# A change to a kernel

A Trainium2 kernel in raw Bass. Each change is traced through the code before it is run; then its result is given, and at the end why.

## The inputs

From the reference program:

~~~python
kernel_name = 'mk_perceiver_d1_seqx_r8_d3f6a2'
~~~

The reference program's inputs, by name, type and shape:

~~~text
x: float32 [1, 128, 512]
ctx_4096: float32 [1, 2048, 512]
mask_BxSxS2_ff0: float32 [1, 128, 2048]
L0_xattn_wq: float32 [512, 4096]
L0_xattn_wk: float32 [512, 1024]
L0_xattn_wv: float32 [512, 1024]
L0_xattn_wo: float32 [4096, 512]
L0_attn_in_proj_w: float32 [18560, 512]
L0_attn_conv_w: float32 [10240, 1, 4]
L0_attn_conv_b: float32 [10240]
L0_attn_dt_bias: float32 [128]
L0_attn_A_log: float32 [128]
L0_attn_D: float32 [128]
L0_attn_norm_weight: float32 [8192]
L0_attn_out_proj_w: float32 [512, 8192]
L0_ffn_weight_quantized: int32 [131072]
L0_ffn_weight_scales: float32 [512, 32]
L0_ffn_weight_zero_points: int32 [512, 32]
L0_ffn_bias: float32 [512]
~~~

## The kernel

This version passes the check below. Parts that the changes do not touch are left out, as marked.

~~~python
from contextlib import ExitStack
import numpy as np
import concourse.bass as bass
from concourse import mybir
F32 = mybir.dt.float32
F32R = mybir.dt.float32r
I32 = mybir.dt.int32
ALU = mybir.AluOpType
ACT = mybir.ActivationFunctionType
X_AXIS = mybir.AxisListType.X
P = 128
DM = 512
KC = DM // P
# ... lines 14 to 19 left out
INTER = 8192
CH = INTER // 512
# ... lines 22 to 26 left out
BCC = 4
XT_TILES = INTER // P + 4 * BCC
NG = 8
QG = 32
PAIRS = (slice(0, KC // 2), slice(KC // 2, KC))
HALVES = (slice(0, DM // 2), slice(DM // 2, DM))
# ... lines 33 to 36 left out
def at_least(eng, sem, count):
    if not isinstance(count, int) or count > 0:
        eng.wait_ge(sem, count)
def keep_wait_apart(eng):
    eng.nop(nofuse=True)
def build(nc, x, mask, ctx_t, rope_k_cos, rope_k_sin, rope_q_cos, rope_q_sin, wk, wv, wq, wo, w_dt, w_bc,
          w_hs, w_gate, w_out, conv_w, conv_b, dt_bias, a_log, d_skip, norm_w, q_packed, q_scale, q_zero,
          q_bias, out):
    with ExitStack() as whole:
        def sb(name, shape, dt=F32, scope=whole):
            return scope.enter_context(nc.sbuf_tensor(name, shape, dt))
        xres = sb("xres", [P, DM])
        for_q = ExitStack()
        qx_lo = sb("qx_lo", [P, KC, P], F32R, for_q)
        qx_hi = sb("qx_hi", [P, KC, P], F32R, for_q)
        for_q.close()
        xn = sb("xn", [P, DM])
        bias_bc = sb("bias_bc", [P, DM])
# ... lines 55 to 65 left out
        attn = ExitStack()
# ... lines 67 to 77 left out
        third = ExitStack()
# ... lines 79 to 82 left out
        third.close()
        diagonal = ExitStack()
        diag_hi = sb("diag_hi", [P, HG, P], F32R, diagonal)
        diagonal.close()
# ... lines 87 to 93 left out
        arriving = ExitStack()
        wk_raw = sb("wk_raw", [P, KC, DH], F32, arriving)
        wv_raw = sb("wv_raw", [P, KC, DH], F32, arriving)
        wqo_raw = sb("wqo_raw", [P, KC, 512], F32, arriving)
        arriving.close()
# ... lines 99 to 111 left out
        stage = ExitStack()
        ctx_raw = sb("ctx_raw", [P, KB, KC, 512], F32, stage)
        stage.close()
        output = ExitStack()
        sb("probs_of_three", [P, HG - 1, SK], F32, output)
        attn_hi = sb("attn_hi", [P, HG, P], F32R, output)
        attn_lo = sb("attn_lo", [P, HG, P], F32R, output)
        output.close()
        turned = ExitStack()
        probs_r = sb("probs_r", [P, HG, SK], F32R, turned)
        diag_lo = probs_r[:, :, 0:P]
        turned.close()
        probs = sb("probs", [P, HG, SK], F32, attn)
        attn.close()
# ... lines 126 to 135 stand in the diff
        cb = sb("cb", [P, XT_TILES], F32, mam)
        nw = sb("nw", [P, INTER // P], F32, mam)
        d_bc = sb("d_bc", [P, MH], F32, mam)
        dtb_bc = sb("dtb_bc", [P, MH], F32, mam)
        alog_bc = sb("alog_bc", [P, MH], F32, mam)
        scale_sb = sb("scale_sb", [P, KC, QG], F32, mam)
        zero_sb = sb("zero_sb", [P, KC, QG], I32, mam)
        packed = sb("packed", [P, KC, DM // 2], I32, mam)
        after_decay = ExitStack()
        digits = sb("digits", [P, KC, DM // 2, 2], I32, after_decay)
        weights = sb("weights", [P, KC, DM], F32, after_decay)
        wT = sb("wT", [P, KC, DM], F32, after_decay)
        after_decay.close()
        decay = sb("decay", [P, MH, P], F32, mam)
        pre = ExitStack()
        bc_acc = sb("bc_acc", [P, 4 * BCC, P], F32, pre)
# ... lines 152 to 158 stand in the diff
        dt_x = sb("dt_x", [P, MH], F32, mam)
        dt_t = sb("dt_t", [P, 4, MH], F32, mam)
        dt = sb("dt", [P, MH], F32, mam)
        a_dt = sb("a_dt", [P, MH], F32, mam)
        x_dt = sb("x_dt", [P, 2, HC, PH], F32, mam)
        x_skip = sb("x_skip", [P, 2, 512], F32, mam)
        gate = sb("gate", [P, 2, 512], F32, mam)
        y = sb("y", [P, 2, 512], F32, mam)
        conv = sb("conv", [P, 2, 4, P], F32, mam)
        hsT = sb("hsT", [P, 2, 4, P], F32, mam)
        pre = ExitStack()
        steps_hi = sb("steps_hi", [P, HC, P], F32R, pre)
        steps_lo = sb("steps_lo", [P, HC, P], F32R, pre)
# ... lines 172 to 179 stand in the diff
        square_sum = sb("square_sum", [P, 2], F32, mam)
        ms = sb("ms", [P, 1], F32, mam)
        ms_eps = sb("ms_eps", [P, 1], F32, mam)
        group_scale = sb("group_scale", [P, 1], F32, mam)
        mam.close()
        bank = [whole.enter_context(nc.psum_tensor(f"bank{i}", [P, 512], F32)) for i in range(8)]
        ring_a = bank[0:4]
        ring_b = bank[4:6]
        pv_bank, oq_bank = bank[6], bank[7]
        dt_bank = bank[1]
        bc_bank = [bank[0], bank[2], bank[3], bank[4]]
        segsum_bank = [bank[5], bank[6], bank[7], bank[1]]
        def ygT_bank(t, last_chunk):
            return bank[3] if last_chunk and t >= 2 else bank[5]
        names = """consts_ready below_ready ones_r_ready below_r_ready x_in mask_in tables_in bias_in wk_in wv_in
            wq_in wo_in out_stored xres_half_added norm_stats norm_agg norm_eps norm_rstd xn_ready xnT_mm xnT_ready
            qx_hi_ready qx_lo_ready first_wq_hi first_wq_lo wq_hi_ready wq_lo_ready wo_hi_ready wo_lo_ready
            attn_hi_ready attn_lo_ready ctx_hi_ready ctx_lo_ready wk_hi_ready wk_lo_ready wv_hi_ready wv_lo_ready
            kproj_ready krope_mul krope_add k_hi_ready k_lo_ready qproj_ready qrope_mul qrope_add qT_mm qT_hi_ready
            qT_lo_ready vproj_ready v_copied vT_mm v_hi_ready v_lo_ready scores_ready scores_masked neg_max_ready
            probs_ready pT_mm pt_hi_ready pt_lo_ready pv_ready inv_sum_ready inv_hi_ready inv_lo_ready diag_ready
            bcast_mm bcast_ready attn_out_ready oproj_ready res_added small_in dequant_in dt_in gate_in0 gate_in1
            hs_in0 hs_in1 wout_in0 wout_in1 dt_mm dt_step dt_act neg_a a_dt_ready bc_mm bc_tap bc_tap_added bc_conv
# ... lines 203 to 209 stand in the diff
        first_ctx_in = [whole.enter_context(nc.semaphore(f"first_ctx_in{i}")) for i in range(2)]
        ctx_in = [whole.enter_context(nc.semaphore(f"ctx_in{b}")) for b in range(KB)]
        rope_k_in = [whole.enter_context(nc.semaphore(f"rope_k_in{b}")) for b in range(KB)]
        gate_in, hs_in, wout_in = ([s[f"{n}{i}"] for i in range(2)] for n in ("gate_in", "hs_in", "wout_in"))
        block = whole.enter_context(nc.Block())
        @block.sync
        def _(sp):
            sp.dma_start(xres[:, :], x).then_inc(s["x_in"], 16)
            sp.dma_start(wk_raw[:, :, :], wk[0]).then_inc(s["wk_in"], 16)
# ... lines 219 to 224 left out
            for i, two in enumerate(PAIRS):
# ... lines 226 to 258 left out
            for i in range(BCC):
                ring, sem = (w_gate_sb, gate_in) if i < 2 else (w_out_sb, wout_in)
# ... lines 261 to 263 left out
            for dst, src in ((dtb_bc, dt_bias), (alog_bc, a_log), (d_bc, d_skip)):
                sp.dma_start(dst[:, :], src.partition_broadcast(P)).then_inc(s["small_in"], 16)
            sp.dma_start(cw[:, :, :], conv_w).then_inc(s["small_in"], 16)
            sp.dma_start(cb[:, :], conv_b).then_inc(s["small_in"], 16)
            sp.dma_start(nw[:, :], norm_w).then_inc(s["small_in"], 16)
# ... lines 269 to 277 left out
            for i in range(2):
                sp.wait_ge(s["bc_mm"], i + 3)
                sp.dma_start(w_out_sb[:, i, :, :], w_out[i]).then_inc(wout_in[i], 16)
            def refill(n, i, hs, gate, out_w):
# ... lines 282 to 288 left out
                if out_w:
                    sp.wait_ge(s["out_mm"], c)
                    sp.dma_start(w_out_sb[:, 1 - i, :, :], w_out[c + 1]).then_inc(wout_in[1 - i], 16)
# ... lines 292 to 295 left out
            with sp.Fori(1, CH // 2 - 2) as n:
                refill(n, 0, True, True, True)
                refill(n, 1, True, True, True)
            refill(CH // 2 - 2, 0, True, True, True)
            refill(CH // 2 - 2, 1, False, True, True)
            refill(CH // 2 - 1, 0, False, False, True)
            for i, cols in enumerate(HALVES):
                sp.wait_ge(s["ffn_added"], i + 1)
                sp.dma_start(out[:, cols], xres[:, cols]).then_inc(s["out_stored"], 16)
            sp.wait_ge(s["out_stored"], 32)
        @block.tensor
        def _(pe):
            def pairs(dst, left_hi, left_lo, right_hi, right_lo, first, last):
                pe.matmul(dst, left_hi, right_hi, start=first, stop=False)
                pe.matmul(dst, left_hi, right_lo, start=False, stop=False)
                return pe.matmul(dst, left_lo, right_hi, start=False, stop=last)
# ... lines 312 to 316 left out
            def first_head(g):
                return isinstance(g, int) and g == 0
            def project_k_block(g, b):
# ... lines 320 to 323 left out
                for c in range(KC):
                    if first_head(g):
                        pe.wait_ge(s["ctx_lo_ready"], 2 * b + c // 2 + 1 if b < 2 else b + 3)
                    last = pairs(ring_a[b][:, :], wk_hi[:, c, :], wk_lo[:, c, :],
# ... lines 328 to 330 left out
            def project_q(g):
                if first_head(g):
                    pe.wait_ge(s["qx_lo_ready"], 1)
                for c in range(KC):
# ... lines 335 to 338 left out
                    last = pairs(oq_bank[:, :], qx_hi[:, c, :], qx_lo[:, c, :], wqo_hi[:, c, :], wqo_lo[:, c, :],
# ... lines 340 to 356 left out
            def project_v_block(g, b):
# ... lines 358 to 360 left out
                for c in range(KC):
                    last = pairs(ring_a[b][:, :], wv_hi[:, c, :], wv_lo[:, c, :],
# ... lines 363 to 378 left out
            def scores(g):
                pe.wait_ge(s["qT_lo_ready"], g + 1)
                for h in range(HG):
                    for b in range(KB):
# ... lines 383 to 388 left out
                        pairs(ring_a[b][:, :], qT_hi[:, h, :], qT_lo[:, h, :], k_hi[:, b * 512:(b + 1) * 512],
# ... lines 390 to 404 left out
            def attend(g, last_head):
                for t in range(KT + 2):
# ... lines 407 to 412 left out
                    if t == sum_steps(last_head)[2]:
                        if first_head(g) or not isinstance(g, int):
# ... lines 415 to 422 left out
                    if t >= 2:
                        j = t - 2
                        pe.wait_ge(s["pt_lo_ready"], KT * g + j + 1)
                        last = pairs(pv_bank[:, :], v_hi[:, j, :], v_lo[:, j, :], pt_hi[j % 3], pt_lo[j % 3],
                                     j == 0, j == KT - 1)
                last.then_inc(s["pv_ready"], 1)
            def project_out(g):
                pe.wait_ge(s["wo_lo_ready"], g + 1)
                pe.wait_ge(s["attn_lo_ready"], g + 1)
                for h in range(HG):
                    last = pairs(oq_bank[:, :], attn_hi[:, h, :], attn_lo[:, h, :], wqo_hi[:, h, :], wqo_lo[:, h, :],
# ... lines 434 to 462 left out
            for dst, cols in zip((oq_bank, bank[0]), HALVES):
                for h in range(HG):
                    pe.wait_ge(s["attn_lo_ready"], G + h // 2)
                    last = pairs(dst[:, 0:DM // 2], attn_hi[:, h, :], attn_lo[:, h, :], wqo_hi[:, h, cols],
                                 wqo_lo[:, h, cols], h == 0, h == HG - 1)
# ... lines 468 to 474 left out
            def project_transposed(dst, w, done):
                for t in range(4):
                    for c in range(KC):
                        last = pe.matmul(dst[:, t * P:(t + 1) * P], w[:, c, t * P:(t + 1) * P], xnT[:, c, :],
                                         start=c == 0, stop=c == KC - 1)
                last.then_inc(done, 1)
            for i in range(BCC):
                ring, sem = (w_gate_sb, gate_in) if i < 2 else (w_out_sb, wout_in)
                pe.wait_ge(sem[i % 2], 16)
                project_transposed(bc_bank[i], ring[:, i % 2, :, :], s["bc_mm"])
            def segment_sums(n):
                for j in range(2):
                    at_least(pe, s["decay_ready"], 4 * n + j - 3)
# ... lines 488 to 495 left out
                for j in range(2):
                    at_least(pe, s["decay_ready"], 4 * n + j - 1)
# ... lines 498 to 500 left out
                              start=True, stop=True).then_inc(s["odd_mm"], 1)
            pe.wait_ge(s["below_r_ready"], 1)
            segment_sums(0)
            with pe.Fori(1, CH // 2) as n:
                segment_sums(n)
            def hs_step(n, i):
                pe.wait_ge(hs_in[i], 16 * n + 16)
                if not (isinstance(n, int) and n == 0):
# ... lines 509 to 536 stand in the diff
                if not last_chunk and not (isinstance(n, int) and n == 0):
                    hs_step(n + i, 1 - i)
                pe.wait_ge(s["hs_act"], c + 1)
                at_least(pe, s["x_ready"], c)
                for t in range(4):
                    last = pe.transpose(bank[3][:, t * P:(t + 1) * P], hsT[:, i, t, :], ident[:, :])
                last.then_inc(s["hsT_mm"], 1)
                if first:
                    pe.wait_ge(s["xnT_lo_ready"], 1)
                    pe.wait_ge(s["first_gate_lo"], 2)
                else:
                    pe.wait_ge(s["gate_lo_ready"], c)
                at_least(pe, s["gate_act"], c)
                for k in range(KC):
                    last = pairs(bank[2][:, :], xnT_hi[:, k, :], xnT_lo[:, k, :], w_gate_hi[:, k, :],
# ... lines 552 to 554 left out
                pe.wait_ge(s["m_ready"], c + 1)
                at_least(pe, s["y_sum"], c)
                for h in range(HC):
                    last = pe.matmul(bank[4][:, h * PH:(h + 1) * PH], m_t[:, i, h, :], x_dt[:, i, h, :],
                                     start=True, stop=True)
                last.then_inc(s["y_mm"], 1)
                if not first:
                    out_step(n + i - 1, 1 - i)
                else:
# ... lines 564 to 570 stand in the diff
                last.then_inc(s["ygT_mm"], 1)
            pe.wait_ge(s["bc_tap"], 4)
            pe.wait_ge(s["bc_conv"], 4)
            hs_step(0, 0)
            pe.wait_ge(s["decay_ready"], 2 * CH)
            hs_step(0, 1)
            pe.wait_ge(s["bc_act_ready"], BCC)
            pe.wait_ge(s["decay_ready"], 2 * CH)
            for g in range(G):
                last = pe.matmul(bank[5 + g // 4][:, (g % 4) * P:(g % 4 + 1) * P], bc_act[:, g, :], bc_act[:, 8 + g, :],
                                 start=True, stop=True)
            last.then_inc(s["g_mm"], 1)
# ... lines 583 to 585 left out
            with pe.Fori(1, CH // 2 - 1) as n:
                chunk_step(n, 0, False, False)
                chunk_step(n, 1, False, False)
            chunk_step(CH // 2 - 1, 0, False, False)
            chunk_step(CH // 2 - 1, 1, False, True)
            out_step(CH // 2 - 1, 1)
            def transpose_weights(c):
                for o in range(KC):
                    last = pe.transpose(bank[1 + c][:, o * P:(o + 1) * P], weights[:, o, c * P:(c + 1) * P],
# ... lines 595 to 603 left out
            for dst, cols in zip((bank[5], bank[0]), HALVES):
                for c in range(KC):
                    pe.wait_ge(s["wT_ready"], c + 1)
                    last = pe.matmul(dst[:, 0:DM // 2], xnT[:, c, :], wT[:, c, cols], start=c == 0, stop=c == KC - 1)
                last.then_inc(s["ffn_mm"], 1)
        @block.scalar
        def _(act):
            def wq_high(g):
                act.wait_ge(s["wq_in"], 16 * (g + 1))
                act.activation(wqo_hi[:, :, :], wqo_raw[:, :, :], ACT.Copy).then_inc(s["wq_hi_ready"], 1)
            def wo_high(g):
                act.wait_ge(s["wo_in"], 16 * (g + 1))
                act.activation(wqo_hi[:, :, :], wqo_raw[:, :, :], ACT.Copy).then_inc(s["wo_hi_ready"], 1)
            def attn_high(g):
                act.wait_ge(s["attn_out_ready"], g + 1)
                act.activation(attn_hi[:, :, :].rearrange("p h t -> p (h t)"), probs[:, 1, 0:512], ACT.Copy)\
                    .then_inc(s["attn_hi_ready"], 1)
            def q_high(g):
                act.wait_ge(s["qT_mm"], g + 1)
                act.activation(qT_hi[:, :, :].rearrange("p h t -> p (h t)"), ring_b[0][:, :], ACT.Copy)\
                    .then_inc(s["qT_hi_ready"], 1)
            def k_high(g, b):
                act.wait_ge(s["krope_add"], KB * g + b + 1)
                act.activation(k_hi[:, b * 512:(b + 1) * 512], rope_a[:, (b + 1) % 2, :], ACT.Copy)\
# ... lines 628 to 635 left out
            def v_copy(g, b):
# ... lines 637 to 640 left out
                act.activation(rope_b[:, b % 2, :], ring_a[b][:, :], ACT.Copy).then_inc(s["v_copied"], 1)
            def v_high(g, b):
                act.wait_ge(s["vT_mm"], KB * g + b + 1)
                act.activation(v_hi[:, 4 * b:4 * b + 4, :].rearrange("p t d -> p (t d)"), ring_b[b % 2][:, :],
                               ACT.Copy).then_inc(s["v_hi_ready"], 1)
            def v_rest(g):
                for b in range(KB - 1):
                    v_high(g, b)
                    if b == 0 and not (isinstance(g, int) and g == 0):
# ... lines 650 to 664 left out
            def pt_high(g, last_head):
                for t in range(KT):
# ... lines 667 to 671 left out
                    act.activation(pt_hi[t % 3], ring_b[(t + 1) % 2][:, :], ACT.Copy).then_inc(s["pt_hi_ready"], 1)
                    if t == sum_steps(last_head)[3]:
                        act.wait_ge(s["bcast_mm"], g + 1)
                        act.activation(probs[:, 2, 0:512], oq_bank[:, :], ACT.Copy).then_inc(s["bcast_ready"], 1)
                if not last_head:
                    v_copy(g + 1, 1)
            def ctx_high(b, pieces=slice(0, KC)):
                act.activation(ctx_hi[:, pieces, b * 512:(b + 1) * 512], ctx_raw[:, b, pieces, :], ACT.Copy)\
                    .then_inc(s["ctx_hi_ready"], 1)
            act.wait_ge(first_ctx_in[0], 16)
            ctx_high(0, PAIRS[0])
            act.wait_ge(s["xnT_mm"], 1)
            act.activation(qx_hi[:, :, :].rearrange("p c t -> p (c t)"), oq_bank[:, :], ACT.Copy)\
                .then_inc(s["qx_hi_ready"], 1)
            act.wait_ge(first_ctx_in[1], 16)
            ctx_high(0, PAIRS[1])
            act.wait_ge(s["wq_in"], 16)
            for two, done in zip(PAIRS, (s["first_wq_hi"], s["wq_hi_ready"])):
                act.activation(wqo_hi[:, two, :], wqo_raw[:, two, :], ACT.Copy).then_inc(done, 1)
            act.wait_ge(ctx_in[1], 16)
            ctx_high(1, PAIRS[0])
            ctx_high(1, PAIRS[1])
# ... lines 694 to 717 left out
            for i in range(2):
                act.wait_ge(s["attn_out_ready"], G + i)
                act.activation(attn_hi[:, 2 * i:2 * i + 2, :].rearrange("p h t -> p (h t)"),
                               probs[:, 1, 256 * i:256 * (i + 1)], ACT.Copy).then_inc(s["attn_hi_ready"], 1)
            act.wait_ge(s["xnT_mm"], 2)
            act.activation(xnT[:, :, :].rearrange("p c t -> p (c t)"), oq_bank[:, :], ACT.Copy)\
                .then_inc(s["xnT_ready"], 1)
            act.wait_ge(s["xnT_ready"], 1)
            act.activation(xnT_hi[:, :, :], xnT[:, :, :], ACT.Copy).then_inc(s["xnT_hi_ready"], 1)
# ... lines 727 to 732 left out
            for i in range(BCC):
                act.wait_ge(s["bc_mm"], i + 1)
                for t in range(4):
                    tile = 4 * i + t
                    act.activation(bc_acc[:, tile, :], bc_bank[i][:, t * P:(t + 1) * P], ACT.Identity,
                                   bias=cb[:, INTER // P + tile:INTER // P + tile + 1],
                                   scale=cw[:, INTER // P + tile, 3:4]).then_inc(s["bc_tap"], 1)
            def decays(n):
                for i in range(2):
                    for j in range(2):
                        act.wait_ge(s["odd_mm" if i else "even_mm"], 2 * n + j + 1)
                        act.activation(
                            decay[:, bass.ds(16 * n + 8 * i + 4 * j, 4), :].rearrange("p h l -> p (h l)"),
                            segsum_bank[2 * i + j][:, :], ACT.Exp).then_inc(s["decay_ready"], 1)
            decays(0)
            with act.Fori(1, CH // 2) as n:
                decays(n)
            for i in range(BCC):
                act.wait_ge(s["bc_conv"], 4 * (i + 1))
                act.activation(bc_act[:, 4 * i:4 * i + 4, :].rearrange("p t l -> p (t l)"),
                               bc_acc[:, 4 * i:4 * i + 4, :].rearrange("p t l -> p (t l)"), ACT.Silu)\
                    .then_inc(s["bc_act_ready"], 1)
# ... lines 755 to 768 stand in the diff
                if not (isinstance(n, int) and n == 0):
                    act.wait_ge(s["hs_act"], c - 1)
                for t in range(4):
                    act.activation(conv[:, i, t, :], bank[i][:, t * P:(t + 1) * P], ACT.Identity,
                                   bias=cb[:, bass.ds(4 * c + t, 1)],
                                   scale=cw[:, bass.ds(4 * c + t, 1), 3:4].rearrange("p a b -> p (a b)"))\
                        .then_inc(s["hs_tap"], 1)
            def silu_step(n, i):
                c = 2 * n + i
                act.wait_ge(s["hs_conv"], 12 * (c + 1))
                if not (isinstance(n, int) and n == 0):
# ... lines 780 to 782 left out
            def chunk_act(n, i, last_chunk):
                c = 2 * n + i
                if not last_chunk:
                    tap_step(n + i, 1 - i)
                act.wait_ge(s["gate_mm"], c + 1)
                if not (isinstance(n, int) and n == 0):
                    act.wait_ge(s["y_gated"], c - 1)
                act.activation(gate[:, i, :], bank[2][:, :], ACT.Silu).then_inc(s["gate_act"], 1)
# ... lines 791 to 797 stand in the diff
                if not (isinstance(n, int) and n == 0 and i == 0):
                    act.wait_ge(s["square_ready"], c)
# ... lines 800 to 809 stand in the diff
            silu_step(0, 0)
            chunk_act(0, 0, False)
            chunk_act(0, 1, False)
            with act.Fori(1, CH // 2 - 1) as n:
                chunk_act(n, 0, False)
                chunk_act(n, 1, False)
            chunk_act(CH // 2 - 1, 0, False)
            chunk_act(CH // 2 - 1, 1, True)
            for c in range(KC):
                if c == 2:
                    act.wait_ge(s["xnT_mm"], 3)
                    act.activation(xnT[:, :, :].rearrange("p c t -> p (c t)"), oq_bank[:, :], ACT.Copy)\
                        .then_inc(s["xnT_ready"], 1)
                act.wait_ge(s["wT_mm"], c + 1)
                act.activation(wT[:, c, :], bank[1 + c][:, :], ACT.Copy).then_inc(s["wT_ready"], 1)
        @block.vector
        def _(dve):
# ... lines 827 to 830 left out
            def layer_norm(n):
# ... lines 832 to 834 left out
                dve.tensor_scalar(xn[:, :], xres[:, :], mean_var[:, 0:1], rstd[:, 0:1], ALU.subtract, ALU.mult)\
                    .then_inc(s["xn_ready"], 1)
            def k_rotate(g, b):
                blk, slot = slice(b * 512, (b + 1) * 512), (b + 1) % 2
                dve.wait_ge(s["kproj_ready"], KB * g + b + 1)
                if b == 0 and not (isinstance(g, int) and g == 0):
# ... lines 841 to 846 left out
                dve.tensor_tensor(rope_a[:, slot, :], ring_a[b][:, :], cos_k[:, blk], ALU.mult)
                dve.tensor_tensor(rope_b[0:64, slot, :], ring_a[b][64:128, :], sin_k[64:128, blk], ALU.mult)
                dve.tensor_tensor(rope_b[64:128, slot, :], ring_a[b][0:64, :], sin_k[0:64, blk], ALU.mult)\
# ... lines 850 to 853 left out
            def q_rotate(g):
# ... lines 855 to 859 left out
                dve.tensor_tensor(rope_a[:, 0, :].rearrange("p (h d) -> p h d", d=DH // 2),
                                  oq_bank[:, :].rearrange("p (h d) -> p h d", d=DH // 2), cos, ALU.mult)
                dve.scalar_tensor_tensor(qb[:, :, 0, :], q[:, :, 1, :], -1.0, sin, ALU.mult, ALU.mult)
                dve.tensor_tensor(qb[:, :, 1, :], q[:, :, 0, :], sin, ALU.mult).then_inc(s["qrope_mul"], 1)
# ... lines 864 to 866 left out
            def q_low(g):
                dve.wait_ge(s["qT_hi_ready"], g + 1)
                dve.tensor_tensor(qT_lo[:, :, :].rearrange("p h t -> p (h t)"), ring_b[0][:, :],
                                  qT_hi[:, :, :].rearrange("p h t -> p (h t)").bitcast(F32), ALU.subtract)\
# ... lines 871 to 878 left out
            def v_low(g, b):
                dve.wait_ge(s["v_hi_ready"], KB * g + b + 1)
                dve.tensor_tensor(v_lo[:, 4 * b:4 * b + 4, :].rearrange("p t d -> p (t d)"), ring_b[b % 2][:, :],
                                  v_hi[:, 4 * b:4 * b + 4, :].rearrange("p t d -> p (t d)").bitcast(F32),
                                  ALU.subtract).then_inc(s["v_lo_ready"], 1)
# ... lines 884 to 887 left out
            def mask_scores(g):
                for h in range(HG):
                    for b in range(KB):
# ... lines 891 to 893 left out
                        dve.tensor_tensor_reduce(
                            out=probs[:, h, b * 512:(b + 1) * 512], in0=ring_a[b][:, :],
                            in1=mask_sb[:, b * 512:(b + 1) * 512], scale=1.0, scalar=LOWEST, op0=ALU.add, op1=ALU.max,
# ... lines 897 to 902 left out
            def inverse_sums(g, last_head):
# ... lines 904 to 911 left out
                dve.tensor_scalar(inv_hi[:, :], inv_sum[:, :], 1.0, None, ALU.mult).then_inc(s["inv_hi_ready"], 1)
                dve.wait_ge(s["inv_hi_ready"], g + 1)
                dve.tensor_tensor(inv_lo[:, :], inv_sum[:, :], inv_hi[:, :].bitcast(F32), ALU.subtract)\
                    .then_inc(s["inv_lo_ready"], 1)
                dve.wait_ge(s["k_lo_ready"], KB * (g + (1 if last_head else 2)))
                dve.tensor_tensor(diag_hi[:, :, :], ident[:, :].unsqueeze(1).broadcast_to([P, HG, P]),
                                  inv_hi[:, :].bitcast(F32).unsqueeze(2).broadcast_to([P, HG, P]), ALU.mult)
            def inverse_sums_low(g):
                dve.wait_ge(s["inv_lo_ready"], g + 1)
                dve.wait_ge(s["pT_mm"], KT * g + 1)
                dve.tensor_tensor(diag_lo, ident[:, :].unsqueeze(1).broadcast_to([P, HG, P]),
                                  inv_lo[:, :].bitcast(F32).unsqueeze(2).broadcast_to([P, HG, P]), ALU.mult)\
                    .then_inc(s["diag_ready"], 1)
            def pt_low(g, last_head):
                for t in range(KT):
                    dve.wait_ge(s["pt_hi_ready"], KT * g + t + 1)
                    dve.tensor_tensor(pt_lo[t % 3], ring_b[(t + 1) % 2][:, :], pt_hi[t % 3].bitcast(F32), ALU.subtract)\
# ... lines 929 to 933 left out
            def scale_out(g):
                dve.wait_ge(s["bcast_ready"], g + 1)
                dve.wait_ge(s["pv_ready"], g + 1)
                dve.tensor_tensor(probs[:, 1, 0:512], pv_bank[:, :], probs[:, 2, 0:512], ALU.mult)\
# ... lines 938 to 942 left out
            def attn_low(g):
                dve.wait_ge(s["attn_hi_ready"], g + 1)
                dve.tensor_tensor(attn_lo[:, :, :].rearrange("p h t -> p (h t)"), probs[:, 1, 0:512],
                                  attn_hi[:, :, :].rearrange("p h t -> p (h t)").bitcast(F32), ALU.subtract)\
# ... lines 947 to 951 left out
            def ctx_low(b, i, pieces=slice(0, KC)):
                dve.wait_ge(s["ctx_hi_ready"], i)
                dve.tensor_tensor(ctx_lo[:, pieces, b * 512:(b + 1) * 512], ctx_raw[:, b, pieces, :],
                                  ctx_hi[:, pieces, b * 512:(b + 1) * 512].bitcast(F32), ALU.subtract)\
# ... lines 956 to 959 left out
            ctx_low(0, 1, PAIRS[0])
            dve.wait_ge(s["qx_hi_ready"], 1)
            dve.tensor_tensor(qx_lo[:, :, :].rearrange("p c t -> p (c t)"), oq_bank[:, :],
                              qx_hi[:, :, :].rearrange("p c t -> p (c t)").bitcast(F32), ALU.subtract)\
                .then_inc(s["qx_lo_ready"], 1)
            ctx_low(0, 2, PAIRS[1])
            for two, high, low in zip(PAIRS, ("first_wq_hi", "wq_hi_ready"), ("first_wq_lo", "wq_lo_ready")):
                dve.wait_ge(s[high], 1)
                dve.tensor_tensor(wqo_lo[:, two, :], wqo_raw[:, two, :], wqo_hi[:, two, :].bitcast(F32), ALU.subtract)\
                    .then_inc(s[low], 1)
            ctx_low(1, 3, PAIRS[0])
            ctx_low(1, 4, PAIRS[1])
# ... lines 972 to 996 left out
            for i in range(2):
                two = slice(256 * i, 256 * (i + 1))
                dve.tensor_tensor(probs[:, 1, two], pv_bank[:, two], probs[:, 2, two], ALU.mult)\
                    .then_inc(s["attn_out_ready"], 1)
            for i in range(2):
                two = slice(2 * i, 2 * i + 2)
                dve.wait_ge(s["attn_hi_ready"], G + i)
                dve.tensor_tensor(attn_lo[:, two, :].rearrange("p h t -> p (h t)"), probs[:, 1, 256 * i:256 * (i + 1)],
                                  attn_hi[:, two, :].rearrange("p h t -> p (h t)").bitcast(F32), ALU.subtract)\
                    .then_inc(s["attn_lo_ready"], 1)
            for half, src in enumerate((oq_bank, bank[0])):
                cols = HALVES[half]
                dve.wait_ge(s["o_half_mm"], half + 1)
                dve.tensor_tensor(xres[:, cols], xres[:, cols], src[:, 0:DM // 2], ALU.add)\
# ... lines 1011 to 1017 left out
            dve.scalar_tensor_tensor(dt_t[:, 0, :], dt_x[:, :], -1.0, dt_x[:, :], ALU.mult, ALU.min)\
                .then_inc(s["dt_step"], 1)
            dve.wait_ge(s["xnT_hi_ready"], 1)
            dve.tensor_tensor(xnT_lo[:, :, :], xnT[:, :, :], xnT_hi[:, :, :].bitcast(F32), ALU.subtract)\
# ... lines 1022 to 1032 left out
            dve.tensor_tensor(dt_t[:, 2, :], dt_t[:, 2, :], dt[:, :], ALU.mult).then_inc(s["dt_step"], 1)
# ... lines 1034 to 1036 left out
            dve.tensor_tensor(dt_t[:, 2, :], dt_t[:, 2, :], dt_t[:, 1, :], ALU.mult).then_inc(s["dt_step"], 1)
# ... lines 1038 to 1042 left out
            dve.scalar_tensor_tensor(a_dt[:, :], dt[:, :], -1.0, alog_bc[:, :], ALU.mult, ALU.mult)\
# ... lines 1044 to 1047 left out
            dve.tensor_tensor(a_lo[:, :], a_dt[:, :], a_hi[:, :].bitcast(F32), ALU.subtract)\
                .then_inc(s["a_lo_ready"], 1)
            dve.wait_ge(s["a_lo_ready"], 1)
            def steps_half(n, j):
# ... lines 1052 to 1054 left out
                for part, a_part in ((steps_hi, a_hi), (steps_lo, a_lo)):
                    last = dve.tensor_tensor(part[:, half, :], upper[:, :].unsqueeze(1).broadcast_to([P, 4, P]),
                                             a_part[:, heads].bitcast(F32).unsqueeze(2).broadcast_to([P, 4, P]),
                                             ALU.mult)
                last.then_inc(s["steps_even"], 1)
            def bc_taps(i, steps_between=()):
                dve.wait_ge(s["bc_tap"], 4 * (i + 1))
                for k in range(1, TAPS):
                    if k > 1:
                        dve.wait_ge(s["bc_tap_added"], 4 * (2 * i + k - 1))
                    for t in range(4):
                        tile = 4 * i + t
                        dve.scalar_tensor_tensor(
                            bc_acc[:, tile, k:], bc_bank[i][:, t * P:t * P + P - k],
                            cw[:, INTER // P + tile, TAPS - 1 - k:TAPS - k], bc_acc[:, tile, k:], ALU.mult, ALU.add)\
# ... lines 1070 to 1078 left out
            bc_taps(2, [(n, j) for n in range(2, CH // 2) for j in range(2)])
            bc_taps(3)
            def make_gm():
                dve.wait_ge(s["g_mm"], 1)
                for j in range(2):
                    dve.tensor_tensor(gm[:, 4 * j:4 * j + 4, :],
                                      bank[5 + j][:, :].rearrange("p (g l) -> p g l", g=4),
                                      upper[:, :].unsqueeze(1).broadcast_to([P, 4, P]), ALU.mult)\
                        .then_inc(s["gm_ready"], 1)
            def digits_of_weights():
                dve.wait_ge(s["dequant_in"], 48)
                dve.wait_ge(s["m_ready"], CH // 2)
# ... lines 1091 to 1094 left out
            def subtract_zeros(rows):
                dve.wait_ge(s["digits_ready"], 2)
                for o in rows:
                    dve.tensor_tensor(weights[:, o, :].rearrange("p (g k) -> p g k", g=QG),
                                      digits[:, o, :, :].rearrange("p (g k) two -> p g (k two)", g=QG),
                                      zero_sb[:, o, :].unsqueeze(2).broadcast_to([P, QG, DM // QG]), ALU.subtract)\
                        .then_inc(s["digits_off"], 1)
            def scale_weights():
                dve.wait_ge(s["digits_off"], KC)
                for o in range(KC):
                    last = dve.tensor_tensor(weights[:, o, :].rearrange("p (g k) -> p g k", g=QG),
                                             weights[:, o, :].rearrange("p (g k) -> p g k", g=QG),
                                             scale_sb[:, o, :].unsqueeze(2).broadcast_to([P, QG, DM // QG]), ALU.mult)
                last.then_inc(s["weights_ready"], 1)
            def gate_low(n, i):
# ... lines 1110 to 1123 stand in the diff
                for k in range(1, TAPS):
                    if k > 1:
                        dve.wait_ge(s["hs_conv"], 12 * c + 4 * (k - 1))
                    for t in range(4):
                        w = cw[:, bass.ds(4 * c + t, 1), TAPS - 1 - k:TAPS - k].rearrange("p a b -> p (a b)")
                        dve.scalar_tensor_tensor(conv[:, i, t, k:], bank[i][:, t * P:t * P + P - k], w,
                                                 conv[:, i, t, k:], ALU.mult, ALU.add).then_inc(s["hs_conv"], 1)
            def add_group(n):
                dve.wait_ge(s["out_mm"], 2 * (n + 1))
                dve.wait_ge(s["scale_ready"], n + 1)
                dve.scalar_tensor_tensor(xres[:, :], bank[6][:, :], group_scale[:, 0:1], xres[:, :], ALU.mult, ALU.add)\
                    .then_inc(s["out_added"], 1)
                dve.wait_ge(s["out_added"], n + 1)
            def chunk_dve(n, i, first_group, last_chunk):
                c = 2 * n + i
                last_but_one = isinstance(n, int) and n == CH // 2 - 1 and i == 0
                dve.wait_ge(s["hsT_mm"], c + 1)
                if not first_group:
                    dve.wait_ge(s["y_mm"], c - 1)
                hs = bank[3][:, :].rearrange("p (h d) -> p h d", h=HC)
                dve.tensor_tensor(x_dt[:, i, :, :], hs, dt[:, bass.ds(HC * c, HC)].unsqueeze(2)
                                  .broadcast_to([P, HC, PH]), ALU.mult)
                dve.tensor_tensor(x_skip[:, i, :].rearrange("p (h d) -> p h d", h=HC), hs,
# ... lines 1147 to 1153 stand in the diff
                    conv_step(n + i, 1 - i)
                dve.wait_ge(s["y_mm"], c + 1)
                dve.wait_ge(s["x_ready"], c + 1)
                if not first_group:
                    dve.wait_ge(s["ygT_mm"], c - 1)
                    dve.wait_ge(s["square_ready"], c - 1)
                dve.tensor_tensor(y[:, i, :], bank[4][:, :], x_skip[:, i, :], ALU.add).then_inc(s["y_sum"], 1)
                dve.wait_ge(s["y_sum"], c + 1)
# ... lines 1162 to 1177 stand in the diff
            make_gm()
            dve.wait_ge(s["gate_hi_ready"], 1)
            dve.tensor_tensor(w_gate_lo[:, 0, PAIRS[1], :], w_gate_sb[:, 0, PAIRS[1], :],
                              w_gate_hi[:, PAIRS[1], :].bitcast(F32), ALU.subtract).then_inc(s["first_gate_lo"], 1)
            chunk_dve(0, 0, True, False)
            chunk_dve(0, 1, True, False)
            with dve.Fori(1, CH // 2 - 1) as n:
                chunk_dve(n, 0, False, False)
                chunk_dve(n, 1, False, False)
            digits_of_weights()
            chunk_dve(CH // 2 - 1, 0, False, False)
            chunk_dve(CH // 2 - 1, 1, False, True)
            scale_weights()
            dve.wait_ge(s["scale_ready"], CH // 2)
            for half, src in enumerate((bank[6], bank[0])):
                cols = HALVES[half]
                dve.wait_ge(s["out_half_mm"], half + 1)
                dve.scalar_tensor_tensor(xres[:, cols], src[:, 0:DM // 2], group_scale[:, 0:1], xres[:, cols],
                                         ALU.mult, ALU.add).then_inc(s["xres_half_added"], 1)
# ... lines 1197 to 1202 left out
            for half, src in enumerate((bank[5], bank[0])):
                cols = HALVES[half]
                dve.wait_ge(s["ffn_mm"], half + 1)
                dve.tensor_tensor(xres[:, cols], xres[:, cols], src[:, 0:DM // 2], ALU.add)\
                    .then_inc(s["ffn_added"], 1)
        @block.gpsimd
        def _(pool):
# ... lines 1210 to 1214 left out
            def split_weight(raw, hi, lo, arrived, hi_done, lo_done, g):
# ... lines 1216 to 1219 left out
                pool.tensor_tensor(lo[:, :, :], raw[:, :, :], hi[:, :, :].bitcast(F32), ALU.subtract)\
                    .then_inc(lo_done, 1)
            def k_low(g):
                for b in range(KB):
                    blk = slice(b * 512, (b + 1) * 512)
                    pool.wait_ge(s["k_hi_ready"], KB * g + b + 1)
                    pool.tensor_tensor(k_lo[:, blk], rope_a[:, (b + 1) % 2, :], k_hi[:, blk].bitcast(F32),
                                       ALU.subtract)\
# ... lines 1228 to 1232 left out
            def wqo_low(hi_ready, done, g):
                pool.wait_ge(hi_ready, g + 1)
                pool.tensor_tensor(wqo_lo[:, :, :], wqo_raw[:, :, :], wqo_hi[:, :, :].bitcast(F32), ALU.subtract)\
# ... lines 1236 to 1260 left out
            def steps_odd_chunk(n):
                for j in range(2):
                    if not (isinstance(n, int) and n == 0):
                        pool.wait_ge(s["odd_mm"], 2 * n + j - 1)
                    pool.tensor_tensor(
                        steps[:, 4 * j:4 * j + 4, :], upper[:, :].unsqueeze(1).broadcast_to([P, 4, P]),
                        a_dt[:, bass.ds((2 * n + 1) * HC + 4 * j, 4)].unsqueeze(2).broadcast_to([P, 4, P]),
                        ALU.mult).then_inc(s["steps_odd"], 1)
            pool.wait_ge(s["a_dt_ready"], 1)
# ... lines 1270 to 1279 stand in the diff
                    pool.wait_ge(s["gm_ready"], 2)
                    pool.wait_ge(s["decay_ready"], 2 * CH)
                else:
                    pool.wait_ge(s["y_mm"], c - 1)
                pool.tensor_tensor(m_t[:, i, :, :], decay[:, bass.ds(HC * c, HC), :], gm[:, :, :], ALU.mult)\
                    .then_inc(s["m_ready"], 1)
            def group_norm(n):
                pool.wait_ge(s["square_ready"], 2 * (n + 1))
                pool.tensor_tensor(ms[:, :], square_sum[:, 0:1], square_sum[:, 1:2], ALU.add).then_inc(s["ms_sum"], 1)
                pool.wait_ge(s["ms_sum"], n + 1)
                keep_wait_apart(pool)
                pool.tensor_scalar(ms_eps[:, :], ms[:, :], NG / INTER, EPS, ALU.mult, ALU.add)\
                    .then_inc(s["ms_eps_ready"], 1)
                pool.wait_ge(s["ms_eps_ready"], n + 1)
                at_least(pool, s["out_added"], n)
                pool.tensor_tensor(group_scale[:, :], ms_eps[:, :], half_neg[:, :], ALU.pow)\
                    .then_inc(s["scale_ready"], 1)
            pool.wait_ge(s["gate_hi_ready"], 1)
            pool.tensor_tensor(w_gate_lo[:, 0, PAIRS[0], :], w_gate_sb[:, 0, PAIRS[0], :],
                               w_gate_hi[:, PAIRS[0], :].bitcast(F32), ALU.subtract).then_inc(s["first_gate_lo"], 1)
            decay_products(0, 0)
# ... lines 1301 to 1314 stand in the diff
def _rope_tables():
    freq = _F(1.0) / _F(10000.0) ** (np.arange(0, DH, 2, dtype=_F) / _F(DH))
    angle = np.arange(SK, dtype=_F)[:, None] * freq[None, :].astype(_F)
    cos, sin = np.cos(angle.astype(np.float64)), np.sin(angle.astype(np.float64))
    k_cos = np.concatenate([cos.T, cos.T]).astype(_F)
    k_sin = np.concatenate([sin.T, -sin.T]).astype(_F)
    q_scale = 1.0 / np.sqrt(float(DH))
    return k_cos, k_sin, (cos[:P] * q_scale).astype(_F), (sin[:P] * q_scale).astype(_F)
def kernel(**inputs):
# ... lines 1324 to 1331 left out
    laid = {
# ... lines 1333 to 1339 left out
        "wo": a["L0_xattn_wo"].reshape(G, HG, DH, DM).transpose(0, 2, 1, 3),
# ... lines 1341 to 1344 left out
        "w_out": a["L0_attn_out_proj_w"].T.reshape(CH, 4, P, DM).transpose(0, 2, 1, 3),
# ... lines 1346 to 1351 left out
        "q_packed": a["L0_ffn_weight_quantized"].reshape(KC, P, DM // 2).transpose(1, 0, 2),
# ... lines 1353 to 1361 left out
    args.append(nc.dram_tensor("out_x", (P, DM), F32, kind="ExternalOutput").ap())
    build(nc, *args)
    r = run_bass_kernel_spmd(nc, [arrays], core_ids=[0])
    return r.results[0]["out_x"].reshape(1, P, DM)
~~~

## The check

Each version is built for the chip and then run in the instruction-level simulator with its race detector on. The run must end, and the outputs must be finite and agree with the reference within bounds. A version can fail by a data race, a semaphore race, a deadlock, NaN or inf, wrong values, a read of memory that it has not written, or a refusal by the build. The simulator fills memory that was never written with NaN and refuses most reads of bytes that still belong to an earlier tile.

## Change 1, to the kernel above

~~~diff
--- before.py
+++ after.py
@@ -126,10 +126,9 @@
         mam = ExitStack()
         arriving = ExitStack()
         w_gate_sb = sb("w_gate_sb", [P, 2, KC, 512], F32, arriving)
-        w_out_sb = sb("w_out_sb", [P, 2, KC, 512], F32, arriving)
         arriving.close()
         w_gate_lo = sb("w_gate_lo", [P, 2, KC, 512], F32R, mam)
-        w_out_lo = sb("w_out_lo", [P, 2, KC, 512], F32R, mam)
+        w_out_sb = sb("w_out_sb", [P, 2, KC, 512], F32, mam)
         w_hs_sb = sb("w_hs_sb", [P, 2, KC, 512], F32, mam)
         w_dt_sb = sb("w_dt_sb", [P, KC, MH], F32, mam)
         cw = sb("cw", [P, XT_TILES, TAPS], F32, mam)
@@ -152,7 +151,6 @@
         bc_act = sb("bc_act", [P, 4 * BCC, P], F32, pre)
         pre.close()
         w_gate_hi = sb("w_gate_hi", [P, KC, 512], F32R, mam)
-        w_out_hi = sb("w_out_hi", [P, 2, KC, 512], F32R, mam)
         xnT_hi = sb("xnT_hi", [P, KC, P], F32R, mam)
         xnT_lo = sb("xnT_lo", [P, KC, P], F32R, mam)
         gm = sb("gm", [P, G, P], F32, mam)
@@ -172,8 +170,7 @@
         steps = sb("steps", [P, HC, P], F32, pre)
         pre.close()
         m_t = sb("m_t", [P, 2, HC, P], F32, mam)
-        y_gT_hi = sb("y_gT_hi", [P, 4, P], F32R, mam)
-        y_gT_lo = sb("y_gT_lo", [P, 4, P], F32R, mam)
+        y_gT = sb("y_gT", [P, 2, 4, P], F32, mam)
         below_r = sb("below_r", [P, P], F32R, mam)
         a_hi = sb("a_hi", [P, MH], F32R, mam)
         a_lo = sb("a_lo", [P, MH], F32R, mam)
@@ -203,7 +200,7 @@
             bc_act_ready steps_even steps_odd even_mm odd_mm a_hi_ready a_lo_ready decay_ready g_mm gm_ready
             digits_ready digits_off weights_ready wT_mm wT_ready hs_mm hs_tap hs_conv hs_act hsT_mm x_ready m_ready
             gate_mm gate_act y_mm y_sum y_gated square_ready xnT_hi_ready xnT_lo_ready gate_hi_ready gate_lo_ready
-            first_gate_lo wout_hi_ready wout_lo_ready last_wout_lo ygT_mm ygT_hi_ready ygT_lo_ready out_mm ms_sum
+            first_gate_lo ygT_mm ygT_ready out_mm ms_sum
             ms_eps_ready scale_ready out_added ffn_mm ffn_bias ffn_added o_half_mm out_half_mm last_exp
             last_sum_ready""".split()
         s = {n: whole.enter_context(nc.semaphore(n)) for n in names}
@@ -509,28 +506,26 @@
                     pe.wait_ge(s["hs_conv"], 12 * (2 * n + i - 1))
                 project_transposed(bank[i], w_hs_sb[:, i, :, :], s["hs_mm"])
             def out_step(n, i):
-                if isinstance(n, int) and n == CH // 2 - 1 and i == 1:
-                    pe.wait_ge(s["last_wout_lo"], 2)
-                else:
-                    pe.wait_ge(s["wout_lo_ready"], 2 * n + i + 1)
-                if not (isinstance(n, int) and n == CH // 2 - 1):
-                    pe.wait_ge(s["ygT_lo_ready"], 4 * (2 * n + i + 1))
+                last_group = isinstance(n, int) and n == CH // 2 - 1
+                pe.wait_ge(wout_in[i], 16 * n + 32)
+                if not last_group:
+                    pe.wait_ge(s["ygT_ready"], 4 * (2 * n + i + 1))
                 if i == 0:
                     at_least(pe, s["out_added"], n)
-                if isinstance(n, int) and n == CH // 2 - 1:
+                if last_group:
                     for dst, cols in zip((bank[6], bank[0]), HALVES):
                         for t in range(4):
-                            pe.wait_ge(s["ygT_lo_ready"], 4 * (2 * n + i) + t + 1)
-                            last = pairs(dst[:, 0:DM // 2], y_gT_hi[:, t, :], y_gT_lo[:, t, :], w_out_hi[:, i, t, cols],
-                                         w_out_lo[:, i, t, cols], i == 0 and t == 0, i == 1 and t == 3)
+                            pe.wait_ge(s["ygT_ready"], 4 * (2 * n + i) + t + 1)
+                            last = pe.matmul(dst[:, 0:DM // 2], y_gT[:, i, t, :], w_out_sb[:, i, t, cols],
+                                             start=i == 0 and t == 0, stop=i == 1 and t == 3)
                         if i == 1:
                             last.then_inc(s["out_half_mm"], 1)
                     if i == 0:
                         last.then_inc(s["out_mm"], 1)
                     return
                 for t in range(4):
-                    last = pairs(bank[6][:, :], y_gT_hi[:, t, :], y_gT_lo[:, t, :], w_out_hi[:, i, t, :],
-                                 w_out_lo[:, i, t, :], i == 0 and t == 0, i == 1 and t == 3)
+                    last = pe.matmul(bank[6][:, :], y_gT[:, i, t, :], w_out_sb[:, i, t, :],
+                                     start=i == 0 and t == 0, stop=i == 1 and t == 3)
                 last.then_inc(s["out_mm"], 1)
             def chunk_step(n, i, first, last_chunk):
                 c = 2 * n + i
@@ -564,7 +559,7 @@
                     hs_step(1, 0)
                 pe.wait_ge(s["y_gated"], c + 1)
                 if not (isinstance(n, int) and n == 0 and i == 0):
-                    pe.wait_ge(s["ygT_lo_ready"], 4 * c)
+                    pe.wait_ge(s["ygT_ready"], 4 * c)
                 for t in range(4):
                     last = pe.transpose(ygT_bank(t, last_chunk)[:, t * P:(t + 1) * P], y[:, i, t * P:(t + 1) * P],
                                         ident[:, :])
@@ -755,14 +750,6 @@
             def gate_high(n, i):
                 act.wait_ge(gate_in[i], 16 * n + 32)
                 act.activation(w_gate_hi[:, :, :], w_gate_sb[:, i, :, :], ACT.Copy).then_inc(s["gate_hi_ready"], 1)
-            def out_high(n, i):
-                act.wait_ge(wout_in[i], 16 * n + 32)
-                if isinstance(n, int) and n == 0:
-                    if i == 0:
-                        act.wait_ge(s["g_mm"], 1)
-                else:
-                    act.wait_ge(s["out_mm"], 2 * n + i - 1)
-                act.activation(w_out_hi[:, i, :, :], w_out_sb[:, i, :, :], ACT.Copy).then_inc(s["wout_hi_ready"], 1)
             def tap_step(n, i):
                 c = 2 * n + i
                 act.wait_ge(s["hs_mm"], c + 1)
@@ -791,7 +778,6 @@
                 if not last_chunk:
                     gate_high(n + i, 1 - i)
                     silu_step(n + i, 1 - i)
-                out_high(n, i)
                 act.wait_ge(s["y_gated"], c + 1)
                 if i == 0:
                     at_least(act, s["ms_sum"], n)
@@ -800,10 +786,10 @@
                 act.activation(bank[7][:, :], y[:, i, :], ACT.Square, accum_out=square_sum[:, i:i + 1])\
                     .then_inc(s["square_ready"], 1)
                 act.wait_ge(s["ygT_mm"], c + 1)
-                at_least(act, s["out_mm"], c)
+                at_least(act, s["out_mm"], c - 1)
                 for t in range(4):
-                    act.activation(y_gT_hi[:, t, :], ygT_bank(t, last_chunk)[:, t * P:(t + 1) * P], ACT.Identity,
-                                   scale=nw[:, bass.ds(4 * c + t, 1)]).then_inc(s["ygT_hi_ready"], 1)
+                    act.activation(y_gT[:, i, t, :], ygT_bank(t, last_chunk)[:, t * P:(t + 1) * P], ACT.Identity,
+                                   scale=nw[:, bass.ds(4 * c + t, 1)]).then_inc(s["ygT_ready"], 1)
             tap_step(0, 0)
             act.wait_ge(s["bc_act_ready"], BCC)
             gate_high(0, 0)
@@ -1110,14 +1096,6 @@
                 dve.wait_ge(s["gate_hi_ready"], 2 * n + i + 1)
                 dve.tensor_tensor(w_gate_lo[:, i, :, :], w_gate_sb[:, i, :, :], w_gate_hi[:, :, :].bitcast(F32),
                                   ALU.subtract).then_inc(s["gate_lo_ready"], 1)
-            def ygT_low(n, i, last_chunk=False):
-                c = 2 * n + i
-                for t in range(4):
-                    if last_chunk or t == 0:
-                        dve.wait_ge(s["ygT_hi_ready"], 4 * c + (2 * (t // 2 + 1) if last_chunk else 4))
-                    dve.scalar_tensor_tensor(y_gT_lo[:, t, :], ygT_bank(t, last_chunk)[:, t * P:(t + 1) * P],
-                                             nw[:, bass.ds(4 * c + t, 1)], y_gT_hi[:, t, :].bitcast(F32),
-                                             ALU.mult, ALU.subtract).then_inc(s["ygT_lo_ready"], 1)
             def conv_step(n, i):
                 c = 2 * n + i
                 dve.wait_ge(s["hs_tap"], 4 * (c + 1))
@@ -1147,7 +1125,6 @@
                                   d_bc[:, bass.ds(HC * c, HC)].unsqueeze(2).broadcast_to([P, HC, PH]), ALU.mult)\
                     .then_inc(s["x_ready"], 1)
                 if last_chunk:
-                    ygT_low(n, 0)
                     add_group(n - 1)
                     subtract_zeros((0, 1))
                 else:
@@ -1162,16 +1139,11 @@
                 dve.wait_ge(s["gate_act"], c + 1)
                 dve.tensor_tensor(y[:, i, :], y[:, i, :], gate[:, i, :], ALU.mult).then_inc(s["y_gated"], 1)
                 if last_chunk:
-                    dve.wait_ge(s["wout_hi_ready"], CH)
-                    dve.tensor_tensor(w_out_lo[:, 1, PAIRS[1], :], w_out_sb[:, 1, PAIRS[1], :],
-                                      w_out_hi[:, 1, PAIRS[1], :].bitcast(F32), ALU.subtract)\
-                        .then_inc(s["last_wout_lo"], 1)
                     subtract_zeros((2, 3))
                 else:
                     gate_low(n + i, 1 - i)
                 if last_but_one:
                     return
-                ygT_low(n, i, last_chunk)
                 if i == 0 and not first_group:
                     add_group(n - 1)
             conv_step(0, 0)
@@ -1270,10 +1242,6 @@
             steps_odd_chunk(0)
             with pool.Fori(1, CH // 2) as n:
                 steps_odd_chunk(n)
-            def out_low(n, i):
-                pool.wait_ge(s["wout_hi_ready"], 2 * n + i + 1)
-                pool.tensor_tensor(w_out_lo[:, i, :, :], w_out_sb[:, i, :, :], w_out_hi[:, i, :, :].bitcast(F32),
-                                   ALU.subtract).then_inc(s["wout_lo_ready"], 1)
             def decay_products(n, i):
                 c = 2 * n + i
                 if isinstance(n, int) and n == 0:
@@ -1301,14 +1269,8 @@
             decay_products(0, 1)
             with pool.Fori(1, CH // 2) as n:
                 decay_products(n, 0)
-                out_low(n - 1, 0)
                 decay_products(n, 1)
                 group_norm(n - 1)
-                out_low(n - 1, 1)
-            out_low(CH // 2 - 1, 0)
-            pool.wait_ge(s["wout_hi_ready"], CH)
-            pool.tensor_tensor(w_out_lo[:, 1, PAIRS[0], :], w_out_sb[:, 1, PAIRS[0], :],
-                               w_out_hi[:, 1, PAIRS[0], :].bitcast(F32), ALU.subtract).then_inc(s["last_wout_lo"], 1)
             group_norm(CH // 2 - 1)
             norm_scale(3)
 _F = np.float32
~~~

### Trace

1. The diff, in order:
 - Allocation: `w_out_sb` leaves the `arriving` scope and takes the place of `w_out_lo` in `mam`.
 - `w_out_hi` (`[P, 2, KC, 512]`) goes, between `w_gate_hi` and `xnT_hi`.
 - `y_gT_hi` and `y_gT_lo` become `y_gT [P, 2, 4, P]`.
 - Semaphores `wout_*`, `last_wout_lo`, `ygT_hi_ready` and `ygT_lo_ready` go; `ygT_ready` comes.
 - PE `out_step`: single fp32 matmuls, waiting on `wout_in` and `ygT_ready`.
 - PE `chunk_step`: waits on `ygT_ready`, 4c.
 - ACT: `out_high` goes; `out_mm` is waited to c - 1; `y_gT[:, i, t, :]` is written.
 - DVE: `ygT_low`, its calls and half of the last low part go.
 - Pool: `out_low`, its calls and the other half go.

2. The `w_out_sb` move. Before, `w_gate_sb` and `w_out_sb` filled 2 x 16 KiB in `arriving`, which closed, and `w_gate_lo` and `w_out_lo` lay on the same bytes. Now `w_gate_lo` covers `w_gate_sb` (16 KiB) and `w_out_sb` follows it at its old offset. `w_hs_sb` stays where it was. The low part no longer overwrites the arrived weights, so PE reads what the DMA wrote. Closed.

3. Weight arrival. The bc projections use `w_out_sb` for i = 2 and 3 with `wout_in` at 16. After that `sp.wait_ge(s["bc_mm"], i + 3)` guards the loads of `w_out[0]` and `w_out[1]`, which bring each semaphore to 32. `pe.wait_ge(wout_in[i], 16 * n + 32)` gives 32 for n = 0, 80 for n = 3 and 144 for n = 7. One load per slot and group gives the same counts. Does a refill overwrite a slot still being read? `sp.wait_ge(s["out_mm"], c)` stands before the load of chunk c + 1 into slot 1 - i, which held chunk c - 1. The c-th increment comes from the out step of chunk c - 1. For c = 14 the wait is 14, and `out_mm` reaches 15 in all. The matmul carries the increment, so its read is over. This closes.

4. The `y_gT` ring. ACT writes slot i for chunk c after `at_least(act, s["out_mm"], c - 1)`. The previous user of the slot is chunk c - 2, whose out step raises `out_mm` to c - 1. For c = 0 and 1 the counts are -1 and 0 and are skipped; for c = 15 the count is 14. PE waits on `ygT_ready` at 4(c + 1), or tile by tile in the last group. There are four increments per chunk, 64 in all. The transposes of chunk c wait for 4c, so bank 5 has been read. The last chunk's bank 3 is freed by `x_ready` ahead of `y_gated`. Fine.

5. Could the new waits form a cycle? PE in `chunk_step` for chunk c runs the out step of c - 1, which needs `ygT_ready` 4c. ACT makes it at the end of `chunk_act` for c - 1, after `ygT_mm` c, issued one chunk earlier. `add_group` on DVE needs `out_mm` 2(n + 1) and `scale_ready`. Pool's `group_norm` needs only `square_ready` and `out_added` n, and its wait for `out_low` is gone. No cycle appears.

6. Operands: fp32 `y_gT` and fp32 `w_out_sb` go to a plain fp32 matmul, the form `project_transposed` already takes. The output is at most 512 columns, one bank. Legal.

7. Now the removal of `w_out_hi`. What lies in its place? The `pre` scope just before it holds `bc_acc [P, 4 * BCC, P]`, 16 x 128 x 4 = 8192 bytes, and `bc_act`, another 8192. `pre.close()` frees both. Call the base B. `bc_acc` is B..B+8191 and `bc_act` is B+8192..B+16383. Next `w_gate_hi [P, KC, 512]` takes 4 x 512 x 4 = 8192, exactly the bytes of `bc_acc`. Before, `w_out_hi` took 16384 bytes from B+8192 and so covered all of `bc_act`. The removed `out_high` had `act.wait_ge(s["g_mm"], 1)` for i = 0 in group 0, which guarded just that overlay.

8. Now `xnT_hi [P, KC, P]` (2048 bytes) starts at B+8192, `xnT_lo` at B+10240, and `gm` (G = 8, 4096 bytes) at B+12288..B+16383. So `xnT_hi` lies on `bc_act` tiles 0..3, `xnT_lo` on tiles 4..7, and `gm` on tiles 8..15. Earlier these three began at B+24576, clear of `bc_act`.

9. Are the lifetimes disjoint? ACT writes `xnT_hi` at `act.activation(xnT_hi[:, :, :], xnT[:, :, :], ACT.Copy)`, before the bc taps. DVE writes `xnT_lo` after `xnT_hi_ready`, before `bc_taps`. Later ACT runs `act.activation(bc_act[:, 4 * i:4 * i + 4, :]...ACT.Silu)` for i = 0..3. With i = 0 it overwrites all of `xnT_hi`, and with i = 1 all of `xnT_lo`. Both are still needed: each chunk's gate runs `pairs(bank[2][:, :], xnT_hi[:, k, :], xnT_lo[:, k, :], w_gate_hi[:, k, :]`. Chunk 0 issues it after `pe.wait_ge(s["bc_act_ready"], BCC)` and the g matmuls. No printed line writes `xnT_hi` again. All 16 chunks therefore multiply silu of the first bc tiles in place of the normed input.

10. Does `gm` suffer? `make_gm` waits for `g_mm` 1, after which `bc_act` is no longer read. That overlay is harmless.

11. Is the clobbering a race rather than an ordered overwrite? The `xnT_hi` write and the Silu are both on ACT, and the write raises `xnT_hi_ready`, for which DVE waits before its `xnT_lo` write. DVE's `xnT_lo` write and its read of `xnT_hi` precede its `bc_taps` increments of `bc_conv`, and the Silus wait for 4(i + 1) of those. PE's gate reads follow the `bc_act_ready` wait. So every pair is ordered and nothing is unwritten: the bytes are finite silu values, written under the name `bc_act`.

12. Other tensors behind `w_out_hi` also move down by 16 KiB. The attention tensors beneath them are on left-out lines, so that cannot be judged.

13. Weighing: semaphores and ring reuse hold. The certain fault on every schedule is that `bc_act` overwrites `xnT_hi` and `xnT_lo` before the gate projection reads them. The gate then has finite but unrelated values, and these pass through `y`, the group norm and the output projection into `xres`. A refusal of the read as another tensor's bytes is the lesser possibility. The forecast is wrong values.

Verdict before the run: it gives wrong values (chance of passing: 4 in 100).

### Result

The version read memory that it had not written, or went out of bounds.

~~~text
RuntimeError: Attempt to read data for sbuf tensor xnT_hi (id: 86) accessed memory that's potentially conflicting with
  - bc_act (line 47, 
~~~

## Trying a fix

Step 9 found this fault: the refused tensor xnT_hi (id: 86) and the conflicting bc_act are its pair, through the overlay of step 8; the message is cut after "line 47". A repair must keep 16384 bytes behind w_gate_hi, which also restores every later offset.

~~~diff
--- before.py
+++ after.py
@@ -152,4 +152,5 @@
         pre.close()
         w_gate_hi = sb("w_gate_hi", [P, KC, 512], F32R, mam)
+        sb("over_bc_act", [P, 2, KC, 512], F32, mam)
         xnT_hi = sb("xnT_hi", [P, KC, P], F32R, mam)
         xnT_lo = sb("xnT_lo", [P, KC, P], F32R, mam)
~~~

The unused tensor takes the 16384 bytes that w_out_hi held, so xnT_hi and xnT_lo start beyond bc_act again and later tensors return to their offsets; y_gT fills what its two halves filled. The space total equals the passing kernel's, and an unwritten holder already exists in probs_of_three. What remains is a fault hidden behind the first, in the ygT_ready or out_mm waits; recounted, these hold. A pass is likely. Chance of passing: 90 in 100.

The patched version passed the check.

The pass confirms that the single fp32 output matmuls and their waits work once `xnT_hi` and `xnT_lo` lie clear of `bc_act`; the patched version was not run on a chip. It cures the fault and gives up the 16384 bytes that the change freed. The try's "must keep 16384 bytes" is stronger than shown: a gap of 8192 bytes clears `bc_act`. Whether the later offsets must also be restored rests on left-out lines, as step 12 says, and a smaller gap was not run.

## Why change 1 failed

The deciding rule is the check's own: the simulator "refuses most reads of bytes that still belong to an earlier tile". The Silus into `bc_act` come after the copy into `xnT_hi` and take the bytes over, so the next read of `xnT_hi` is refused, however well ordered.

Before the change `w_out_hi` lay between: it alone covered `bc_act`, and `act.wait_ge(s["g_mm"], 1)` held its first write until the matmuls had read `bc_act`.

A chip would be harmed too (not run): by the code's order the gate matmuls would multiply Silu output in place of the normed input.

The trace in hindsight. Steps 7 to 10 found the cause. Step 11 is right about the order and about what the bytes hold: "So every pair is ordered and nothing is unwritten: the bytes are finite silu values, written under the name `bc_act`." Step 13 drew the wrong conclusion from it, that the simulator reads an ordered overwrite by another tensor back as plain values. The check states the opposite. Step 13 named the refusal and ranked it second, though the refusal stops the run before any output is compared.

The sums in steps 7 and 8 hold, the old offset B+24576 included: 8192 + 16384. Step 1's `wout_*` is too wide: the `wout_in` semaphores stay.

To carry over. When a change deletes, shrinks or moves a tensor allocated after a closed scope, re-add the byte offsets of the tensors behind it and compare their lifetimes with the closed scope's tensors. Where an older tensor is written last and the newer one is then read, forecast the simulator's refusal, which meets most such reads, not wrong values.
